# A change to a kernel

A Trainium2 kernel in Tile. Each change is traced through the code before it is run; then its result is given, and at the end why.

## The reference

~~~python
import numpy as np
import jax
import jax.numpy as jnp
def _softmax(x, axis=-1):
    return jax.nn.softmax(x, axis=axis)
def _gelu(x):
    return jax.nn.gelu(x, approximate=True)
def _silu(x):
    return jax.nn.silu(x)
def _sigmoid(x):
    return jax.nn.sigmoid(x)
def _layernorm(x, axis=-1, eps=1e-5):
    m = jnp.mean(x, axis=axis, keepdims=True)
    v = jnp.var(x, axis=axis, keepdims=True)
    return (x - m) / jnp.sqrt(v + eps)
def _scatter_add(tgt, idx, src, axis=0):
    return tgt.at[idx].add(src)
def _segment_sum(src, seg, n):
    return jax.ops.segment_sum(src, seg, n)
kernel_name = 'mk_adj_resnorm_d2_adj_512_0f5a5e'
def setup_inputs(seed: int = 0):
    np.random.seed(seed)
    _w = jnp.asarray
    def _rec_inputs():
        import jax
        import jax.numpy as jnp
        _gk = jax.random.key(seed)
        x = -0.0002928 + 1 * jax.random.normal(jax.random.fold_in(_gk, 1), (2708, 512), jnp.float32)
        _a = jax.random.bernoulli(jax.random.fold_in(_gk, 2), 0.00295421, (2708, 2708))
        _a = jnp.logical_or(_a, jnp.eye(2708, dtype=bool))
        _af = _a.astype(jnp.float32)
        _af = _af * jax.random.uniform(jax.random.fold_in(_gk, 3), (2708, 2708), jnp.float32, 0.05, 1)
        adj = _af
        return x, adj
    x, adj = _rec_inputs()
    def _L0_gnn_setup():
        import jax, jax.numpy as jnp
        import numpy as np
        N = 8192
        DIN = 512
        DOUT = 512
        key = jax.random.key(seed)
        k1, k2, k3 = jax.random.split(key, 3)
        x = jax.random.normal(k1, (N, DIN), dtype=jnp.float32)
        adj = jax.random.uniform(k2, (N, N), dtype=jnp.float32)
        W = jax.random.normal(k3, (DIN, DOUT), dtype=jnp.float32) * (1.0 / np.sqrt(DIN))
        b = jnp.zeros((DOUT,), dtype=jnp.float32)
        return {'x': x, 'adj': adj, 'W': W, 'b': b}
    _L0_gnn_all = _L0_gnn_setup()
    _L0_gnn_in = {k: v for k, v in _L0_gnn_all.items() if k in ('W', 'b', )}
    del _L0_gnn_all
    def _L1_gnn_setup():
        import jax, jax.numpy as jnp
        import numpy as np
        N = 4096
        D = 512
        H = 4
        NEG = -10000000000.0
        ALPHA = 0.3
        key = jax.random.key(seed)
        ks = jax.random.split(key, 8)
        nodes = jax.random.normal(ks[0], (N, D), dtype=jnp.float32)
        adj = (jax.random.uniform(ks[1], (N, N)) < 0.01).astype(jnp.float32)
        adj = jnp.maximum(adj, jnp.eye(N, dtype=jnp.float32))
        s = 0.05
        W_node = jax.random.normal(ks[2], (D, D), dtype=jnp.float32) * s
        b_node = jnp.zeros((D,), dtype=jnp.float32)
        K = jax.random.normal(ks[3], (H, D, D), dtype=jnp.float32) * s
        A_self = jax.random.normal(ks[4], (H, D), dtype=jnp.float32) * s
        A_neigh = jax.random.normal(ks[5], (H, D), dtype=jnp.float32) * s
        return {'nodes': nodes, 'adj': adj, 'W_node': W_node, 'b_node': b_node, 'K': K, 'A_self': A_self, 'A_neigh': A_neigh, 'num_heads': H}
    _L1_gnn_all = _L1_gnn_setup()
    _L1_gnn_in = {k: v for k, v in _L1_gnn_all.items() if k in ('W_node', 'b_node', 'K', 'A_self', 'A_neigh', )}
    del _L1_gnn_all
    return {
        "x": x,
        "adj": adj,
        "L0_gnn_W": _L0_gnn_in["W"],
        "L0_gnn_b": _L0_gnn_in["b"],
        "L1_gnn_W_node": _L1_gnn_in["W_node"],
        "L1_gnn_b_node": _L1_gnn_in["b_node"],
        "L1_gnn_K": _L1_gnn_in["K"],
        "L1_gnn_A_self": _L1_gnn_in["A_self"],
        "L1_gnn_A_neigh": _L1_gnn_in["A_neigh"],
    }
def reference(x, adj, L0_gnn_W, L0_gnn_b, L1_gnn_W_node, L1_gnn_b_node, L1_gnn_K, L1_gnn_A_self, L1_gnn_A_neigh):
    import jax
    import jax.numpy as jnp
    def _L0_gnn_ref(x, adj, W, b):
        import jax, jax.numpy as jnp
        import numpy as np
        N = 8192
        DIN = 512
        DOUT = 512
        rowsum = adj.sum(axis=1)
        d_inv_sqrt = jnp.where(rowsum > 0, rowsum ** (-0.5), 0.0)
        normalized_adj = d_inv_sqrt[:, None] * adj * d_inv_sqrt[None, :]
        support = normalized_adj @ x
        out = support @ W + b
        return jax.nn.relu(out)
    def _L1_gnn_ref(nodes, adj, W_node, b_node, K, A_self, A_neigh, num_heads):
        import jax, jax.numpy as jnp
        import numpy as np
        N = 4096
        D = 512
        H = 4
        NEG = -10000000000.0
        ALPHA = 0.3
        x = nodes @ W_node + b_node
        feats = jnp.einsum('nd,hdf->hnf', x, K)
        s = jnp.einsum('hnf,hf->hn', feats, A_self) + jnp.einsum('hnf,hf->hn', feats, A_neigh)
        s = jnp.where(s > 0, s, ALPHA * s)
        logits = s[:, :, None] + NEG * (1.0 - adj)[None]
        attn = jax.nn.softmax(logits, axis=-1)
        out = jnp.einsum('hij,hjf->hif', attn, feats)
        out = jnp.mean(out, axis=0)
        return jax.nn.relu(out)
    x = _layernorm(x + _L0_gnn_ref(x, adj, L0_gnn_W, L0_gnn_b), axis=-1)
    x = _layernorm(x + _L1_gnn_ref(x, adj, L1_gnn_W_node, L1_gnn_b_node, L1_gnn_K, L1_gnn_A_self, L1_gnn_A_neigh, 4), axis=-1)
    return x
~~~

## The kernel

This version passes the check below. Parts that the changes do not touch are left out, as marked.

~~~python
from contextlib import ExitStack
import concourse.bass as bass
import concourse.tile as tile
from concourse import mybir
from concourse.ap import dram_disjoint_views
from concourse.masks import make_identity
from concourse._compat import with_exitstack
F32 = mybir.dt.float32
I32 = mybir.dt.int32
U32 = mybir.dt.uint32
BF16 = mybir.dt.bfloat16
AF = mybir.ActivationFunctionType
ALU = mybir.AluOpType
AX = mybir.AxisListType
P = 128
# ... lines 16 to 20 left out
EARLY = 18
NLATE = 4
DIRECT = 1
ROOTS_AT = 8
# ... lines 25 to 28 left out
def tile_two_graph_layers(
    ctx: ExitStack,
    tc: tile.TileContext,
    x: bass.AP,
    adj: bass.AP,
    W: bass.AP,
    b: bass.AP,
    W_node: bass.AP,
    b_node: bass.AP,
    K: bass.AP,
    out: bass.AP,
):
    nc = tc.nc
    N, D = x.shape
    H = K.shape[0]
    ND = D // P
    NB = -(-N // P)
    T = 3
    CUT = [0, 7 * P, 14 * P, N]
    NL = 2 * T
    NR = N // P + 2 + NLATE
    NS = N // P
    GROUPS = [0, 4, 12, NB]
    def rows(ib):
        return min(P, N - ib * P)
# ... lines 54 to 57 left out
    def load(t, src, ib, queue=None):
        for lo, hi, r0 in parts(ib):
            (queue or nc.sync).dma_start(out=t[lo:hi], in_=src[r0 + lo : r0 + hi, :])
    def store(dst, t, ib, queue=None):
        for lo, hi, r0 in parts(ib):
            (queue or nc.sync).dma_start(out=dst[r0 + lo : r0 + hi, :], in_=t[lo:hi])
# ... lines 64 to 67 left out
    const = ctx.enter_context(tc.tile_pool(name="const", bufs=1))
    small = ctx.enter_context(tc.tile_pool(name="small", bufs=4))
    dram = ctx.enter_context(tc.tile_pool(name="dram", bufs=1, space=bass.MemoryType.DRAM))
    m_sb = const.tile([P, ND, D], F32, name="m_sb")
    b_3 = const.tile([T, D], BF16, name="b_3")
    c_3 = const.tile([T, D], BF16, name="c_3")
    v_d = dram.tile([N, D], F32, name="v_d")
    u_e = dram.tile([EARLY * P, D], F32, name="u_e")
    u_d = dram.tile([N - EARLY * P, D], F32, name="u_d")
    h_d = dram.tile([N // P * P, D], F32, name="h_d")
    out_views = dram_disjoint_views(out, NLATE + 1)
    ident = const.tile([P, P], F32, name="ident")
    make_identity(nc, ident)
    half_neg = const.tile([P, 8], F32, name="half_neg")
    nc.gpsimd.memset(half_neg, -0.5)
    below = const.tile([T, T - 1], F32, name="below")
# ... lines 84 to 94 left out
    ones = const.tile([P, 1], F32, name="ones")
    nc.gpsimd.memset(ones, 1.0)
    sums = const.tile([P, NB], F32, name="sums")
    dinv = const.tile([P, NB], F32, name="dinv")
    aii = const.tile([P, NB], F32, name="aii")
    vals = const.tile([P, NB, T, 8], F32, name="vals")
    ats = const.tile([P, NB, T, 8], U32, name="ats")
    cols = const.tile([P, NB, T, FOUND], U32, name="cols")
    scaled = const.tile([P, NB, T, FOUND], F32, name="scaled")
    self_d = const.tile([P, NB], F32, name="self_d")
    flag = const.tile([P, NB], F32, name="flag")
    idx = const.tile([P, NB], U32, name="idx")
    bad = const.tile([P, 2 * NB + 3], F32, name="bad")
    tot = const.tile([P, NR], F32, name="tot")
    nms = const.tile([P, NR], F32, name="nms")
    sqs = const.tile([P, NR], F32, name="sqs")
    rss = const.tile([P, NR], F32, name="rss")
    nbs = const.tile([P, NR], F32, name="nbs")
    sds = const.tile([P, NR], F32, name="sds")
    vrs = const.tile([P, NR], F32, name="vrs")
# ... lines 115 to 130 stand in the diff
    for t in (tot, nms, sqs):
        nc.vector.memset(t, 1.0)
    nc.vector.memset(dinv, 1.0)
    before = const.tile([P, P], BF16, name="before")
    every = const.tile([P, P], BF16, name="every")
    place = const.tile([P, P], F32, name="place")
    minus_place = const.tile([P, P], F32, name="minus_place")
    slots = const.tile([P, 2 * P], BF16, name="slots")
    slot_no = const.tile([P, T, 2], F32, name="slot_no")
    third = const.tile([P, T, 1], F32, name="third")
    count_1 = const.tile([P, 1, FOUND], F32, name="count_1")
    own_row = const.tile([P, NB], F32, name="own_row")
    REST = FOUND - DIRECT
    W_REC = 2 + 5 * REST
    packed = const.tile([P, NB, T, W_REC], BF16, name="packed")
    about = const.tile([P, NB, 5], BF16, name="about")
# ... lines 147 to 157 left out
    nc.gpsimd.affine_select(
        out=own_row[:, NS:], in_=own_row[:, NS:], compare_op=ALU.is_ge, fill=0.0, base=N - full - 1,
        pattern=[[0, NB - NS]], channel_multiplier=-1,
# ... lines 161 to 174 left out
    p_acc = main.enter_context(tc.tile_pool(name="p_acc", bufs=3, space=bass.MemoryType.PSUM))
    p_po = main.enter_context(tc.tile_pool(name="p_po", bufs=2, space=bass.MemoryType.PSUM))
    p_one = main.enter_context(tc.tile_pool(name="p_one", bufs=1, space=bass.MemoryType.PSUM))
    hE = main.enter_context(tc.tile_pool(name="hE", bufs=1))
    NE = 8
    h_early = hE.tile([P, NE, D], F32, name="h_early")
# ... lines 181 to 183 left out
    def turn(src, pr, copy):
        ps = p_one.tile([P, ND, P], F32, name="tp")
        for f in range(ND):
            nc.tensor.transpose(ps[:, f, :pr], src[:pr, f * P : (f + 1) * P], ident[:pr, :pr])
        sT = turned.tile([P, ND, P], F32, name="sT", bufs=2)
        copy(sT[:, :, :pr], ps[:, :, :pr])
        return sT
    def times(sT, pr, wt, row_3=None, po=None):
        if po is None:
            po = p_po.tile([P, D], F32, name="po")
        if row_3 is not None:
            start_from(po, pr, row_3)
        for f in range(ND):
            nc.tensor.matmul(
                po[:pr], sT[:, f, :pr], wt[:, f, :], start=(f == 0 and row_3 is None), stop=(f == ND - 1)
            )
        return po
    def stir(n):
# ... lines 202 to 209 stand in the diff
        nc.vector.tensor_copy(dst, left)
    def start_from(ps, pr, row_3):
        nc.tensor.matmul(ps[:pr], every[:T, :pr], row_3, start=True, stop=False)
    def root(dst, src, own=None):
        pr, w = src.shape[0], src.shape[1]
        if own is not None:
            nc.gpsimd.tensor_tensor(src, src, own, op=ALU.add)
        pos = small.tile([P, 2], F32, name="pos")[:pr, :w]
        nc.gpsimd.tensor_scalar(pos, src, 0.0, None, op0=ALU.is_gt)
        nc.gpsimd.tensor_scalar(dst, src, TINY, None, op0=ALU.max)
        nc.gpsimd.tensor_tensor(dst, dst, half_neg[:pr, :w], op=ALU.pow)
        nc.gpsimd.tensor_tensor(dst, dst, pos, op=ALU.mult)
    blocks_a = {}
    scanned = [0]
    n_loaded = [0]
    slot = [0]
    def next_slot(shape):
        t = apool.tile([P, N], F32, name=f"a{slot[0] % SLOTS}")
        slot[0] += 1
        if shape is not None:
            t = t[:, : ND * D].rearrange("p (c d) -> p c d", c=ND)
        return t
    def feed_at():
        return feed[0] - 1 if feed else NB
    def load_blocks():
        while n_loaded[0] < min(NB, scanned[0] + SLOTS, feed_at()):
            i = n_loaded[0]
            blocks_a[i] = next_slot(None)
            load(blocks_a[i], adj, i)
            n_loaded[0] += 1
    def sum_rows(ib):
        pr = rows(ib)
        nc.scalar.activation(
            blocks_a[ib][:pr], blocks_a[ib][:pr], AF.Copy, accum_out=sums[:pr, ib : ib + 1]
        )
    def under_0(ib):
        pr = rows(ib)
        nc.scalar.activation(
            blocks_a[ib][:pr], blocks_a[ib][:pr], AF.Relu, scale=-1.0, accum_out=bad[:pr, NB + ib : NB + ib + 1]
        )
    def diagonal(ib):
        pr = rows(ib)
        sub = blocks_a[ib][:pr, ib * P : ib * P + pr]
        nc.gpsimd.affine_select(
            out=sub, in_=sub, compare_op=ALU.not_equal, fill=0.0, base=0, pattern=[[1, pr]], channel_multiplier=-1
        )
    def find(ib, t):
        pr = rows(ib)
        part = blocks_a[ib][:pr, CUT[t] : CUT[t + 1]]
# ... lines 259 to 274 left out
        ps = p_po.tile([P, D], F32, name="po")
        nc.tensor.matmul(ps[:, : n * T], before, cb.rearrange("p n c -> p (n c)"), start=True, stop=True)
        bases[lo] = ps[:, : n * T].rearrange("p (n c) -> p n c", c=T), cb
    def pack_2(lo, hi):
# ... lines 279 to 289 left out
        nc.vector.tensor_mul(self_d[:, lo:hi], aii[:, lo:hi], dinv[:, lo:hi])
# ... lines 291 to 297 left out
        left = search.tile([P, n, T, REST], F32, name="left")
        nc.vector.tensor_copy(pk[:, :, :, 2, :], V)
        nc.vector.tensor_sub(left, V, pk[:, :, :, 2, :])
        nc.vector.tensor_copy(pk[:, :, :, 3, :], left)
        nc.vector.tensor_sub(pk[:, :, :, 4, :], left, pk[:, :, :, 3, :])
# ... lines 303 to 372 left out
    def search_next():
        ib, t = finds.pop(0)
        find(ib, t)
        if t == T - 1:
            if own:
                passes.append(ib)
# ... lines 379 to 381 left out
            load_blocks()
# ... lines 383 to 388 left out
    def last_group():
        pack_3(GROUPS[2], NB)
        nc.vector.memset(flag[: N - full, NS:], 1.0)
        flags = dl["flags"] = search.tile([P, NB], BF16, name="flags")
        nc.vector.tensor_copy(flags, flag)
    def search_for(i):
        load_blocks()
        while i not in blocks_a:
            search_next()
    search = main.enter_context(tc.tile_pool(name="search", bufs=1, side="right"))
    s_pool = main.enter_context(tc.tile_pool(name="s_pool", bufs=1, side="right"))
    lists_p = search
    pool2 = main.enter_context(tc.tile_pool(name="pool2", bufs=1, side="right"))
# ... lines 402 to 413 stand in the diff
            nc.sync.dma_start(out=km, in_=K[0].rearrange("(c p) e -> p c e", p=P))
            nc.sync.dma_start(out=b_col, in_=b_node.rearrange("(e p) -> p e", p=P))
        else:
            nc.gpsimd.dma_start(out=km, in_=K[k].rearrange("(c p) e -> p c e", p=P), accum_op=ALU.add)
    def turn_weight(e):
# ... lines 419 to 447 stand in the diff
    load_x(feed.pop(0))
    stir(14)
    pos_w = {}
    v_pair = []
    def value(i):
        pr = rows(i)
        if not i % 2:
            v_pair[:] = [pool2.tile([P, 2, D], F32, name=("vs", "xr")[i // 2 % 2], bufs=2)]
        vt = v_pair[0][:, i % 2, :]
        nc.scalar.activation(vt[:pr], pos_w.pop(i)[:pr], AF.Copy, scale=dinv[:pr, i : i + 1])
        if i >= NB - 4:
            store(v_d, vt, i, nc.gpsimd if i < NB - 3 else nc.sync)
        elif i % 2:
# ... lines 461 to 473 stand in the diff
            load_x(feed.pop(0))
        if i + 1 < NB:
            search_for(i + 1)
# ... lines 477 to 496 stand in the diff
        for _ in range(0 if i == NB - 1 else 2 if i else 1):
            if finds[0][0] <= i:
                search_next()
        if i == 11:
            group(0)
        elif i in (13, 14):
            hot(i - 13)
        elif i in (15, 16):
            enlist(i - 15)
            listed(i - 15)
        elif i == NB - 2:
# ... lines 508 to 512 left out
    h_of = {}
    CHUNKS = [c for t in range(T) for c in (("d", t, 0), ("l", 2 * t), ("l", 2 * t + 1))]
# ... lines 515 to 517 left out
        return ib in BY_VECTOR and CHUNKS[c][0] == "d" and (ib >= FREE or c > 0)
    def by_scalar(ib, c):
        return ib < 18 and (ib >= FREE or CHUNKS[c][1] < 4)
    def fetch(t, pr, ap, src):
        nc.gpsimd.indirect_dma_start(
            out=t[:pr], out_offset=None, in_=src, in_offset=bass.IndirectOffsetOnAxis(ap=ap, axis=0)
        )
    ring = [0]
    def row_space():
        ring[0] += 1
        if late is not None and ring[0] % 2:
            return late.tile([P, D], F32, name="g2", bufs=12)
        return g_pool.tile([P, D], F32, name="g", bufs=12)
    def fetch_chunk(ib, c):
        kind, t = CHUNKS[c][:2]
        g = gs[ib, c] = row_space()
# ... lines 534 to 538 left out
    def small_matrix(ib, c):
# ... lines 540 to 544 left out
        if kind == "d":
            r = CHUNKS[c][2]
            nc.scalar.activation(
                s[:pr, :pr], ident[:pr, :pr], AF.Copy, scale=scaled[:pr, ib, t, r : r + 1]
            )
        else:
            _, val, minus_row, minus_val = lists[ib]
            if by_scalar(ib, c):
# ... lines 553 to 556 left out
                nc.scalar.activation(
                    s[:, :pr], s[:, :pr], AF.Relu, scale=minus_val[:, t : t + 1], bias=val[:, t : t + 1]
# ... lines 559 to 563 left out
    def add_chunk(ib, c):
# ... lines 565 to 573 left out
        if first:
            acc[ib] = p_acc.tile([P, D], F32, name="acc")
            if bias_on_pe(ib):
                start_from(acc[ib], pr, b_3)
# ... lines 578 to 585 left out
    def load_own(ib):
        if ib < NS and not ib % 2:
            hi = min(ib + 2, NS)
            vs = pool2.tile([P, 2, D], F32, name="vs", bufs=2)
            xr = pool2.tile([P, 2, D], F32, name="xr", bufs=2)
            nc.sync.dma_start(out=vs[:, : hi - ib], in_=many(v_d, ib, hi))
            nc.sync.dma_start(out=xr[:, : hi - ib], in_=many(x, ib, hi))
            for k in range(ib, hi):
                own[k] = vs[:, k - ib, :], xr[:, k - ib, :]
    def bias_on_pe(ib):
        return ib < 12
    def own_term(ib):
        pr = rows(ib)
        vs = own[ib][0]
        if bias_on_pe(ib):
            if ib in BY_VECTOR:
                nc.scalar.activation(vs[:pr], vs[:pr], AF.Copy, scale=self_d[:pr, ib : ib + 1])
# ... lines 603 to 606 left out
    def norm_1(n, pr, t, ac, vs, xr):
# ... lines 608 to 616 left out
        if n >= ROOTS_AT:
            nc.vector.tensor_scalar(nms[:pr, n : n + 1], tot[:pr, n : n + 1], -1.0 / D, None, op0=ALU.mult)
        return n, pr, t, xr
    def centred(n, pr, t, junk):
        s = slice(n, n + 1)
        if n < ROOTS_AT:
            spread(n, pr, t, junk)
        else:
            nc.scalar.activation(junk[:pr], t[:pr], AF.Square, bias=nms[:pr, s], accum_out=sqs[:pr, s])
# ... lines 626 to 629 left out
    def spread(n, pr, t, junk):
        s = slice(n, n + 1)
        nc.scalar.activation(nms[:pr, s], tot[:pr, s], AF.Copy, scale=-1.0 / D)
        nc.scalar.activation(junk[:pr], t[:pr], AF.Square, bias=nms[:pr, s], accum_out=sqs[:pr, s])
        nc.scalar.activation(sqs[:pr, s], sqs[:pr, s], AF.Copy, scale=1.0 / D, bias=EPS)
    def norm_2(lo, hi):
        s = slice(lo, hi)
        nc.gpsimd.tensor_tensor(rss[:, s], sqs[:, s], half_neg[:, : hi - lo], op=ALU.pow)
    def root_1(lo, hi):
        s = slice(lo, hi)
        nc.scalar.activation(sds[:, s], sqs[:, s], AF.Sqrt, scale=1.0 / D, bias=eps_1)
        nc.vector.tensor_scalar(vrs[:, s], sqs[:, s], 1.0 / D, EPS, op0=ALU.mult, op1=ALU.add)
    def root_2(lo, hi):
        s = slice(lo, hi)
        nc.vector.reciprocal(rss[:, s], sds[:, s])
        nc.vector.tensor_mul(vrs[:, s], vrs[:, s], rss[:, s])
        nc.vector.scalar_tensor_tensor(vrs[:, s], vrs[:, s], -0.5, rss[:, s], op0=ALU.mult, op1=ALU.mult)
        nc.vector.scalar_tensor_tensor(rss[:, s], vrs[:, s], 1.5, rss[:, s], op0=ALU.add, op1=ALU.mult)
        if hi - lo > 1:
            nc.vector.tensor_mul(nbs[:, s], nms[:, s], rss[:, s])
    def norm_3(n, pr, t):
        nc.scalar.activation(
            t[:pr], t[:pr], AF.Identity, bias=nbs[:pr, n : n + 1], scale=rss[:pr, n : n + 1]
        )
    def norm_v(n, pr, t):
        nc.vector.tensor_scalar(
            t[:pr], t[:pr], nms[:pr, n : n + 1], rss[:pr, n : n + 1], op0=ALU.add, op1=ALU.mult
        )
    def space(ib):
        if ib not in h_of:
            h_of[ib] = h_early[:, ib, :] if ib < NE else h_late[:, ib - NE, :]
        return h_of[ib]
    H_ENDS = [4, NE, 12, 16, 19, 20, NS]
    def h_part(lo, hi):
        return h_early[:, lo:hi, :] if hi <= NE else h_late[:, lo - NE : hi - NE, :]
# ... lines 665 to 669 left out
    def turn_h(ib):
        hTs[ib] = turn(space(ib), P if ib == L else rows(ib), nc.scalar.copy)
    products_u = {}
    def u_product(ib):
        pr = P if ib == L else rows(ib)
        on_pe = searching[0]
        products_u[ib] = times(hTs.pop(ib), pr, m_sb, c_3 if on_pe else None), on_pe
    u_pair = []
    def u_store(ib):
        pr = P if ib == L else rows(ib)
        if ib == L:
            ut = dl["u"]
        else:
            if ib >= EARLY - 1:
                ut = row_space()
            else:
                if not ib % 2:
                    u_pair[:] = [pool2.tile([P, 2, D], F32, name="ut", bufs=1)]
                ut = u_pair[0][:, ib % 2, :]
        po, on_pe = products_u.pop(ib)
        if on_pe:
            nc.scalar.copy(ut[:pr], po[:pr])
        else:
            nc.vector.tensor_add(ut[:pr], po[:pr], c_bc[:pr])
        if ib < EARLY - 1:
            if ib % 2 or ib == EARLY - 2:
                lo = ib - ib % 2
                nc.sync.dma_start(out=many(u_e, lo, ib + 1), in_=u_pair[0][:, : ib + 1 - lo])
# ... lines 698 to 704 stand in the diff
        return search.tile([P, NB], F32, name="col", bufs=8)
    searching = [True]
    agenda = {}
    def at(n, f):
        agenda.setdefault(n, []).append(f)
    def largest():
        tops = dl["tops"] = search.tile([P, NB, T + 1], F32, name="qr")
        at = dl["at_top"] = search.tile([P, NB, T + 1], F32, name="left")
        nc.vector.tensor_copy(tops[:, :, :T], vals[:, :, :, 0])
        nc.vector.tensor_copy(tops[:, :, T], aii)
        nc.vector.tensor_copy(at[:, :, :T], cols[:, :, :, 0])
        nc.vector.tensor_copy(at[:, :, T], own_row)
# ... lines 717 to 720 left out
    def largest_2():
        tops, at, nxt, best = (dl.pop(k) for k in ("tops", "at_top", "nxt", "best"))
# ... lines 723 to 726 left out
        nc.vector.tensor_mul(at, at, is_top)
        j = dl["j"] = search.tile([P, NB], F32, name="largest")
        nc.vector.tensor_reduce(j, at, axis=AX.X, op=ALU.max)
# ... lines 730 to 749 left out
        ps = dl["ps_l"] = p_po.tile([P, D], F32, name="po")
# ... lines 751 to 753 left out
        ps = dl.pop("ps_l")
# ... lines 755 to 770 left out
    def list_3():
        told = dl["told_l"] = late.tile([P, NB, 5], BF16, name="told_l")
        left = col()
        nc.vector.tensor_copy(told[:, :, :2], about[:, :, :2])
        nc.vector.tensor_copy(told[:, :, 2], dinv)
        nc.vector.tensor_sub(left, dinv, told[:, :, 2])
        nc.vector.tensor_copy(told[:, :, 3], left)
        nc.vector.tensor_sub(told[:, :, 4], left, told[:, :, 3])
# ... lines 779 to 792 left out
        for ib in range(NB):
# ... lines 794 to 816 left out
    def rank_1():
# ... lines 818 to 824 left out
        nc.vector.tensor_scalar(is_late, dl["j"], float(EARLY * P), None, op0=ALU.is_ge)
        nc.vector.tensor_scalar(free, flag, -1.0, 1.0, op0=ALU.mult, op1=ALU.add)
        nc.vector.tensor_mul(kind[:, 1, :], is_late, free)
    def rank_1b():
        ps = dl["ps"] = p_po.tile([P, D], F32, name="po")
        both = dl["kind"].rearrange("p a b -> p (a b)")
        nc.tensor.matmul(ps[:, : 2 * NB], before, both, start=True, stop=True)
        nc.tensor.matmul(ps[:, 3 * NB : 5 * NB], every, both, start=True, stop=True)
    PAD = 16
    def rank_2():
        ps = dl["ps"]
# ... lines 836 to 848 left out
    def rank_2b():
        ps, incl = dl["ps"], dl["incl"]
        total = ps[:, 3 * NB : 5 * NB].rearrange("p (a b) -> p a b", a=2)
        for a, cap in ((0, CAP), (1, NLATE * P)):
            at = 2 * NB + a
            nc.vector.tensor_scalar(bad[:, at : at + 1], incl[:, a, PAD + NB - 1 :], float(cap), None, op0=ALU.is_gt)
# ... lines 855 to 862 left out
        for k in range(2, NLATE):
# ... lines 864 to 869 left out
    def rank_2c():
        seg = dl["seg"]
        which = late.tile([P, NB, NLATE + 1], BF16, name="which")
        for k in range(NLATE):
# ... lines 874 to 876 left out
        nc.vector.tensor_copy(which[:, :, NLATE], dl["kind"][:, 0, :])
        told = dl["told"] = late.tile([P, NB, 5 * (NLATE + 1)], BF16, name="told")
        shape = [P, NB, NLATE + 1, 5]
# ... lines 880 to 885 left out
    def rank_3b():
        dl["ls"] = tell(dl["told"], (NLATE + 1) * 5)
    def rank_4():
        K = NLATE + 1
# ... lines 890 to 895 left out
        dl.update(read=to_read, sheet=t, row=row)
    def rank_5():
        K = NLATE + 1
# ... lines 899 to 903 left out
        nc.vector.tensor_scalar(other, t[:, :, 4], float(-N), float(N), op0=ALU.mult, op1=ALU.add)
        nc.vector.tensor_add(other, other, row)
        nc.vector.tensor_copy(to_put, other)
        top, first = col()[:, :K], col()[:, :K]
        nc.vector.scalar_tensor_tensor(top, t[:, :, 2], float(P), t[:, :, 3], op0=ALU.mult, op1=ALU.add)
        nc.vector.tensor_copy(top_l, top)
        top_d = search.tile([P, K], U32, name="top_d")
        own_d = search.tile([P, NB], U32, name="own_d")
        put_d = search.tile([P, 1], U32, name="put_d")
        def among_others(dst, src, space):
            nc.vector.tensor_scalar(space, src, float(EARLY * P), float(N), op0=ALU.is_lt, op1=ALU.mult)
            nc.vector.scalar_tensor_tensor(dst, src, float(-EARLY * P), space, op0=ALU.add, op1=ALU.add)
        among_others(top_d, top, first)
        among_others(put_d, other[:, NLATE:], first[:, :1])
        own = col()
        nc.vector.scalar_tensor_tensor(own, flag, float(N), own_row, op0=ALU.mult, op1=ALU.add)
        nc.vector.tensor_copy(put_own, own)
        among_others(own_d, own, col())
        dl.update(put=to_put, top=top_l, top_d=top_d, own=put_own, own_d=own_d, put_d=put_d)
        at = slice(2 * NB + 2, 2 * NB + 3)
        nc.vector.tensor_reduce(bad[:, at], aii, axis=AX.X, op=ALU.min)
        nc.vector.tensor_scalar(bad[:, at], bad[:, at], 0.0, None, op0=ALU.is_lt)
    def listed_a():
        dl["a"] = late.tile([P, N], F32, name="l_a")
        fetch(dl["a"], P, dl["read_l"], adj[:, :])
# ... lines 929 to 931 left out
    def listed_v(jb):
        if jb < NB and not jb % L_V:
            t = late.tile([P, L_V, D], F32, name="l_v", bufs=2)
            hi = min(jb + L_V, NS)
            if hi > jb:
                nc.sync.dma_start(out=t[:, : hi - jb], in_=many(v_d, jb, hi))
            if jb + L_V > NS:
                load(t[:, NS - jb, :], v_d, NS)
# ... lines 940 to 942 left out
    def listed_turn(k):
        js = range(k * FOUR, min((k + 1) * FOUR, NB))
        n = len(js)
        ps = p_po.tile([P, D], F32, name="po").rearrange("p (n c) -> p n c", n=FOUR)
# ... lines 947 to 951 left out
        if kr < P:
            nc.scalar.copy(t[:kr, n - 1], ps[:kr, n - 1])
            n -= 1
        nc.scalar.copy(t[:, :n], ps[:, :n])
# ... lines 956 to 968 left out
    def listed_norm():
        t = h_of[L] = late.tile([P, D], F32, name="l_h")
        dl["u"] = late.tile([P, D], F32, name="l_u")
        nc.vector.scalar_tensor_tensor(t, dl["acc"], dl["d"], b_bc, op0=ALU.mult, op1=ALU.add)
        nc.vector.scalar_tensor_tensor(
            t, t, 0.0, dl["x"], op0=ALU.max, op1=ALU.add, accum_out=tot[:, L : L + 1]
        )
        squares(L, P, t, dl["x"])
    def put(t, dst, rows_at, n=N):
        nc.gpsimd.indirect_dma_start(
            out=dst,
            out_offset=bass.IndirectOffsetOnAxis(ap=rows_at, axis=0),
            in_=t,
            in_offset=None,
            bounds_check=n - 1,
            oob_is_err=False,
        )
    ys = {}
    y_fetched = set()
    def y_fetch(n):
# ... lines 989 to 991 left out
        ys[n] = row_space()
        fetch_some(ys[n], idx[:, n : n + 1], u_e[:, :], EARLY * P)
    def fetch_some(t, at, src, n):
        nc.gpsimd.indirect_dma_start(
            out=t,
            out_offset=None,
            in_=src,
            in_offset=bass.IndirectOffsetOnAxis(ap=at, axis=0),
            bounds_check=n - 1,
            oob_is_err=False,
        )
    def y_1(n):
        t = h_of[n]
        nc.vector.scalar_tensor_tensor(t, ys[n], 0.0, t, op0=ALU.max, op1=ALU.add, accum_out=tot[:, n : n + 1])
        squares(n, P, t, ys.pop(n))
    def y_3(n):
        (norm_3 if n % 3 else norm_v)(n, P, h_of[n])
    ENDS = [4, NE, 12, 16, 19, NS]
    n_pieces = NS + 13
# ... lines 1011 to 1014 left out
    for hi in ENDS:
        for n in range(lo, hi):
            early_y[n].append(lambda n=n: y_fetch(n))
            early_y[n + 6].append(lambda n=n: y_1(n))
        early_y[hi + 7].append(lambda lo=lo, hi=hi: root_1(lo, hi))
        early_y[hi + 8].append(lambda lo=lo, hi=hi: root_2(lo, hi))
        for n in range(lo, hi):
            early_y[hi + 9 + n - lo].append(lambda n=n: y_3(n))
        early_y[hi + 8 + hi - lo].append(lambda lo=lo, hi=hi: out_store(lo, hi))
# ... lines 1024 to 1028 left out
    def y_ahead(k):
        nexts = [n for n in range(NS) if n not in y_fetched][:k]
        for n in nexts:
            y_fetch(n)
    def late_h(k):
        h_of[L + 1 + k] = row_space()
        fetch(h_of[L + 1 + k], P, dl["read"][:, k : k + 1], h_d[:, :])
    late = h_late = b_bc = c_bc = None
    chunks = [(ib, c) for ib in range(NS) for c in range(len(CHUNKS))]
    C = len(CHUNKS)
    fetched, formed = [0], [0]
    in_turn = [(0, c) for c in range(6)] + [(1, c) for c in range(4)] + [(0, c) for c in range(6, C)]
    in_turn += [k for k in chunks if k not in in_turn]
    def fetch_until(n):
        while fetched[0] < min(n, len(chunks)) and in_turn[fetched[0]][0] in lists:
            fetch_chunk(*in_turn[fetched[0]])
            fetched[0] += 1
    def form_until(n):
        while formed[0] < min(n, len(chunks)) and chunks[formed[0]][0] in lists:
            small_matrix(*chunks[formed[0]])
# ... lines 1049 to 1059 stand in the diff
    plan = {
        (0, 4): [lambda: pack_1b(GROUPS[2], NB)],
        (0, 6): [last_group],
        (0, 8): [list_1],
        (1, 1): [list_2],
        (1, 2): [lambda: pack_2(GROUPS[2], NB)],
        (1, 4): [list_3, lambda: lanes(0, dl["lane"])],
        (1, 6): [lambda: lanes(1, dl["lane"])],
        (1, 8): [list_4],
        (2, 1): [list_5],
# ... lines 1070 to 1080 left out
        (5, 8): [rank_4],
        (6, 2): [rank_5],
    }
    LISTED_AT, LISTED_STEP = 2 * C + 6, 3
    hot_next = 2
    listing = {}
    products_l = list(range(NB))
    found_at = None
    def normed(b):
        k = slice(b, b + 1)
# ... lines 1091 to 1119 stand in the diff
        pr = rows(ib)
        for c in range(C):
            n = ib * C + c
            form_until(n + 11)
            fetch_until(n + (9 if n < 14 else 11) + (0 if found_at is None else min(11, max(0, 2 * (ib - found_at - 3)))))
            add_chunk(ib, c)
            group_of = max(g for g in GROUPS if g <= hot_next)
            if (
                c in (0, 5)
                and hot_next < NS
                and hot_next <= ib + (2 if c == 0 else 4)
                and group_of in starts
                and (group_of < GROUPS[2] or (found_at is not None and (found_at + 1, 3) < (ib, c)))
            ):
                hot(hot_next)
                listing[n + 4] = lambda k=hot_next: enlist(k)
                listing[n + 6] = lambda k=hot_next: listed(k)
# ... lines 1137 to 1144 stand in the diff
                under_0(passes.pop(0))
            if c == 2 and not finds and found_at is None:
                pack_1(GROUPS[2], NB)
                searching[0] = False
                found_at = ib
# ... lines 1150 to 1155 stand in the diff
                f()
            if found_at is not None and products_l:
                k = n - found_at * C - LISTED_AT
                if k >= 0 and k % (FOUR * LISTED_STEP) == 0:
                    listed_turn(k // (FOUR * LISTED_STEP))
                if k >= 2 and (k - 2) % LISTED_STEP == 0:
                    listed_product(products_l.pop(0))
                    if not products_l:
                        after_listed(n)
            if n >= GO_AT + 2 and (n - GO_AT) % 4 != 3 and n < len(chunks) - 3:
                pieces_y(1)
        if not finds and not passes and late is None:
            read.close()
            late = main.enter_context(tc.tile_pool(name="late", bufs=1))
            h_late = late.tile([P, NS - NE, D], F32, name="h_late")
            b_bc = late.tile([P, D], F32, name="b_bc")
            nc.sync.dma_start(out=b_bc, in_=bass.AP(tensor=b.tensor, offset=b.offset, ap=[[0, P], [1, D]]))
            c_bc = late.tile([P, D], F32, name="c_bc")
            po = p_po.tile([P, D], F32, name="po")
            nc.tensor.matmul(po, every[:T], c_3, start=True, stop=True)
            nc.scalar.copy(c_bc, po)
        if ib == 11:
            nc.sync.dma_start(out=many(u_e, EARLY - 1, EARLY), in_=h_part(0, 1))
            nc.sync.dma_start(out=many(u_d, 0, NS - EARLY), in_=h_part(1, 1 + NS - EARLY))
# ... lines 1180 to 1186 stand in the diff
    centred(*args)
# ... lines 1188 to 1212 stand in the diff
            ys[n] = row_space()
        k = NLATE if n == L else n - L - 1
        fetch_some(ys[n], dl["top_d"][:, k : k + 1], u_d[:, :], N - EARLY * P)
    half = (len(order) + 1) // 2
    first, second = order[:half], order[half:]
    def rows_out(n):
        k = NLATE if n == L else n - L - 1
        put(h_of[n], out_views[k], dl["put"][:, k : k + 1])
    pieces_y(14)
    bad1 = small.tile([P, 1], F32, name="bad1")
# ... lines 1223 to 1228 left out
    root_1(min(first), max(first) + 1)
    for n in second:
        y_1(n)
        if n == second[0]:
            root_2(min(first), max(first) + 1)
            for k in first:
                y_3(k)
    root_1(second[0], second[-1] + 1)
    for n in first:
        rows_out(n)
    root_2(second[0], second[-1] + 1)
# ... lines 1240 to 1246 left out
    with tc.If(any_bad > 0):
        dense_layers(tc, x, adj, W, m_sb, b, every[:T], c_3, ident, half_neg, out, NB, rows)
def dense_layers(tc, x, adj, W, m_sb, b, every_3, c_3, ident, half_neg, out, NB, rows):
    nc = tc.nc
    N, D = x.shape
    ND = D // P
    with (
        tc.tile_pool(name="dense", bufs=1) as pool,
        tc.tile_pool(name="d_t", bufs=2, space=bass.MemoryType.PSUM) as d_t,
        tc.tile_pool(name="d_z", bufs=2, space=bass.MemoryType.PSUM) as d_z,
    ):
# ... lines 1258 to 1260 left out
        w_sb = pool.tile([P, ND, D], F32, name="dw")
        nc.sync.dma_start(out=w_sb, in_=W.rearrange("(c p) e -> p c e", p=P))
        b_bc = pool.tile([P, D], F32, name="db")
        nc.sync.dma_start(out=b_bc, in_=bass.AP(tensor=b.tensor, offset=b.offset, ap=[[0, P], [1, D]]))
        c_bc = pool.tile([P, D], F32, name="dc")
        ps = d_z.tile([P, D], F32, name="dz")
        nc.tensor.matmul(ps, every_3, c_3, start=True, stop=True)
# ... lines 1268 to 1270 left out
        def load_a(ib):
            a = pool.tile([P, N], F32, name="da")
            nc.sync.dma_start(out=a[: rows(ib)], in_=adj[span(ib), :])
# ... lines 1274 to 1278 left out
        def times(t, pr, wt):
            ps = d_z.tile([P, D], F32, name="dz")
            for f in range(ND):
                nc.tensor.transpose(ps[:, f * P : f * P + pr], t[:pr, f * P : (f + 1) * P], ident[:pr, :pr])
            tT = pool.tile([P, ND, P], F32, name="dtT")
            for f in range(ND):
                nc.vector.tensor_copy(tT[:, f, :pr], ps[:, f * P : f * P + pr])
            po = d_z.tile([P, D], F32, name="dz")
            for f in range(ND):
                nc.tensor.matmul(po[:pr], tT[:, f, :pr], wt[:, f, :], start=(f == 0), stop=(f == ND - 1))
            return po
        def product(a, pr, right):
            z = d_z.tile([P, D], F32, name="dz")
            for jb in range(NB):
# ... lines 1293 to 1296 left out
                nc.scalar.copy(eT[:kr, :pr], ps[:kr, :pr])
                nc.tensor.matmul(z[:pr], eT[:kr, :pr], right[:kr, jb, :], start=(jb == 0), stop=(jb == NB - 1))
            return z
        def norm(t, pr, dst):
            st = pool.tile([P, 6], F32, name="dst")
# ... lines 1302 to 1307 left out
            nc.vector.tensor_scalar(dst, t[:pr], mv[:pr, 0:1], rs[:pr], op0=ALU.subtract, op1=ALU.mult)
        for ib in range(NB):
# ... lines 1310 to 1320 left out
        for ib in range(NB):
            pr = rows(ib)
            a, xt = load_a(ib), load_x(ib)
            z = product(a, pr, v)
# ... lines 1325 to 1329 left out
            norm(t, pr, h[:pr, ib, :])
        for ib in range(NB):
# ... lines 1332 to 1338 left out
            nc.scalar.activation(a[:pr], a[:pr], AF.Exp, bias=mx[:pr], scale=1.0, accum_out=es[:pr])
            nc.vector.reciprocal(es[:pr], es[:pr])
            z = product(a, pr, h)
# ... lines 1342 to 1347 left out
            norm(t, pr, t[:pr])
            nc.sync.dma_start(out=out[span(ib), :], in_=t[:pr])
_INS = ["x", "adj", "L0_gnn_W", "L0_gnn_b", "L1_gnn_W_node", "L1_gnn_b_node", "L1_gnn_K"]
_OUTS = [((2708, 512), "float32")]
def kernel(**inputs):
# ... lines 1353 to 1358 left out
    arrays, args = {}, []
    for name in _INS:
        a = _np.ascontiguousarray(inputs[name])
        arrays[f"in_{name}_dram"] = a
        args.append(nc.dram_tensor(f"in_{name}_dram", a.shape, _mybir.dt.from_np(a.dtype), kind="ExternalInput").ap())
    for i, (shape, dtype) in enumerate(_OUTS):
        dt = _mybir.dt.from_np(_np.dtype(dtype))
        args.append(nc.dram_tensor(f"out_{i}_dram", shape, dt, kind="ExternalOutput").ap())
    with _tile.TileContext(nc) as tc:
        tile_two_graph_layers(tc, *args)
    r = _run(nc, [arrays], core_ids=[0])
    return r.results[0]["out_0_dram"]
~~~

## The check

Each version is built for the chip and then run in the instruction-level simulator with its race detector on. The run must end, and the outputs must be finite and agree with the reference within bounds. A version can fail by a data race, a semaphore race, a deadlock, NaN or inf, wrong values, a read of memory that it has not written, or a refusal by the build. The simulator fills memory that was never written with NaN and refuses most reads of bytes that still belong to an earlier tile. Tile gives a tile its slot at its first write; tiles of one tag take their slots in the order in which the code first writes them, while other ready work may be reordered; a deadlock over slots is found when the kernel is built.

## Change 1, to the kernel above

~~~diff
--- before.py
+++ after.py
@@ -115,16 +115,11 @@
     eps_1 = const.tile([P, 1], F32, name="eps_1")
     nc.gpsimd.memset(eps_1, EPS)
     bad_i = const.tile([1, 1], I32, name="bad_i")
+    bad_i_f = const.tile([1, 1], F32, name="bad_i_f")
     nc.vector.memset(sums, 1.0)
     nc.vector.memset(aii, 0.0)
     full = (N // P) * P
-    nc.sync.dma_start(
-        out=aii[:, : N // P], in_=bass.AP(tensor=adj.tensor, offset=adj.offset, ap=[[N + 1, P], [P * (N + 1), N // P]])
-    )
-    nc.sync.dma_start(
-        out=aii[: N - full, N // P :],
-        in_=bass.AP(tensor=adj.tensor, offset=adj.offset + full * (N + 1), ap=[[N + 1, N - full], [1, 1]]),
-    )
+    nc.scalar.copy(bad_i_f, eps_1[:1])
     nc.vector.memset(vals, 0.0)
     nc.vector.memset(ats, 0)
     nc.vector.memset(bad, 0.0)
@@ -202,8 +197,7 @@
         ps = p_po.tile([P, D], F32, name="po")
         for _ in range(n):
             nc.tensor.transpose(ps[:, :P], ident, ident)
-    def pieces(dst, left):
-        piece = wpool.tile([T, D], BF16, name="piece_3", bufs=1)
+    def pieces(dst, left, piece):
         for k in range(1, T):
             nc.vector.tensor_copy(piece, left)
             nc.vector.scalar_tensor_tensor(left, piece, below[:, k - 1 : k], left, op0=ALU.mult, op1=ALU.add)
@@ -402,12 +396,13 @@
     setup = ExitStack()
     wpool = setup.enter_context(tc.tile_pool(name="wpool", bufs=1, side="right"))
     turned = pool2
-    b_col = wpool.tile([P, ND], F32, name="b_col")
+    b_col = small.tile([P, ND], F32, name="b_col", bufs=1)
     w_sb = wpool.tile([P, ND, D], F32, name="w_sb")
     xs = {}
     feed = list(range(NB))
     w_node = m_sb
-    wT, km = h_early[:, :ND, :], h_early[:, ND : 2 * ND, :]
+    km = h_early[:, ND : 2 * ND, :]
+    wT = pool2.tile([P, 2, D], F32, name="ut", bufs=1), h_early[:, 2:4, :]
     def m_load(k):
         if k == 0:
             nc.sync.dma_start(out=w_node, in_=W_node.rearrange("(c p) e -> p c e", p=P))
@@ -419,29 +414,34 @@
         ps = p_po.tile([P, D], F32, name="po")
         for d in range(ND):
             nc.tensor.transpose(ps[:, d * P : (d + 1) * P], w_node[:, d, e * P : (e + 1) * P], ident)
-        nc.scalar.activation(wT[:, e, :], ps, AF.Copy, scale=1.0 / H)
+        nc.scalar.activation(wT[e // 2][:, e % 2, :], ps, AF.Copy, scale=1.0 / H)
     def weights(d):
         ps = p_po.tile([P, D], F32, name="po")
         for e in range(ND):
-            nc.tensor.matmul(ps, wT[:, e, d * P : (d + 1) * P], km[:, e, :], start=(e == 0), stop=(e == ND - 1))
+            nc.tensor.matmul(ps, wT[e // 2][:, e % 2, d * P : (d + 1) * P], km[:, e, :], start=(e == 0), stop=(e == ND - 1))
         nc.scalar.copy(m_sb[:, d, :], ps)
     b_e = []
     def bias_1():
         ps = p_po.tile([P, D], F32, name="po")
         for e in range(ND):
             nc.tensor.matmul(ps[:T], b_e[e], km[:, e, :], start=(e == 0), stop=(e == ND - 1))
-        c_row = wpool.tile([T, D], F32, name="row_3")
+        both = pool2.tile([P, 2, D], F32, name="ut", bufs=1)
+        c_row = both[:T, 0, :]
         nc.scalar.copy(c_row, ps[:T])
-        return c_row
+        return c_row, both[:T, 1, : D // 2].bitcast(BF16)
     def b_columns():
+        b_all = small.tile([P, ND, T], F32, name="b_e", bufs=1)
         for e in range(ND):
-            t = wpool.tile([P, T], F32, name="b_e", bufs=ND)
+            t = b_all[:, e, :]
             nc.gpsimd.tensor_scalar(t, ident[:, :T], 0.0, 1.0 / H, op0=ALU.mult, op1=ALU.add)
             nc.gpsimd.tensor_scalar(t, t, b_col[:, e : e + 1], None, op0=ALU.mult)
             b_e.append(t)
     def load_x(i):
         xs[i] = wpool.tile([P, D], F32, name="x", bufs=6)
         load(xs[i], x, i)
+    blocks_a[0] = next_slot(None)
+    load(blocks_a[0], adj, 0)
+    n_loaded[0] = 1
     load_x(feed.pop(0))
     for f in range(ND):
         nc.sync.dma_start(out=w_sb[:, f, :], in_=W[f * P : (f + 1) * P, :])
@@ -461,13 +461,20 @@
             nc.gpsimd.dma_start(out=many(v_d, i - 1, i + 1), in_=v_pair[0])
         if i == 0:
             nc.gpsimd.dma_start(out=u_d[full - EARLY * P :, :], in_=vt[: N - full])
-    M_AT = (3, 7, 10, 13)
+    M_AT = (19, 21)
     b_row = wpool.tile([T, D], F32, name="row_3")
     nc.sync.dma_start(out=b_row, in_=bass.AP(tensor=b.tensor, offset=b.offset, ap=[[0, T], [1, D]]))
-    pieces(b_3, b_row)
+    load_blocks()
+    nc.sync.dma_start(
+        out=aii[:, : N // P], in_=bass.AP(tensor=adj.tensor, offset=adj.offset, ap=[[N + 1, P], [P * (N + 1), N // P]])
+    )
+    nc.sync.dma_start(
+        out=aii[: N - full, N // P :],
+        in_=bass.AP(tensor=adj.tensor, offset=adj.offset + full * (N + 1), ap=[[N + 1, N - full], [1, 1]]),
+    )
+    diagonal(0)
+    sum_rows(0)
     xT = {0: turn(xs.pop(0), rows(0), nc.scalar.copy)}
-    search_for(0)
-    diagonal(0)
     for i in range(NB):
         pr = rows(i)
         if feed:
@@ -477,20 +484,19 @@
             diagonal(i + 1)
             xT[i + 1] = turn(xs.pop(i + 1), rows(i + 1), nc.scalar.copy)
         pos_w[i] = times(xT.pop(i), pr, w_sb, po=p_acc.tile([P, D], F32, name="acc"))
-        sum_rows(i)
+        if i:
+            sum_rows(i)
         root(dinv[:pr, i : i + 1], sums[:pr, i : i + 1], aii[:pr, i : i + 1])
         if i:
             value(i - 1)
+        if i == 5:
+            pieces(b_3, b_row, wpool.tile([T, D], BF16, name="piece_3"))
         if i in M_AT:
             m_load(M_AT.index(i))
-        if 10 <= i < 10 + ND:
-            turn_weight(i - 10)
-        elif i == 14:
+        if 18 <= i:
+            turn_weight(i - 18)
+        if i == 20:
             b_columns()
-        elif i == NB - 2:
-            c_row = bias_1()
-        elif i == NB - 1:
-            pieces(c_3, c_row)
         if i == NB - 2:
             pack_1(GROUPS[1], GROUPS[2])
             pack_1b(GROUPS[1], GROUPS[2])
@@ -698,7 +704,7 @@
         elif ib == EARLY - 1:
             put(ut, u_e[:, :], dl["own"][:, ib : ib + 1], EARLY * P)
         elif ib != L:
-            put(ut, u_d[:, :], dl["own_d"][:, ib : ib + 1], N - EARLY * P)
+            return ut
     L = NS
     dl = {}
     def col():
@@ -1049,11 +1055,14 @@
             formed[0] += 1
     form_until(C)
     value(NB - 1)
-    for d in range(ND // 2):
-        weights(d)
     fetch_until(11)
     load_own(0)
     load_own(1)
+    for e in range(ND):
+        at(20 + e, lambda e=e: weights(e))
+    at(2, lambda: m_load(2))
+    at(6, lambda: m_load(3))
+    at(24, lambda: pieces(c_3, *bias_1()))
     for _ in range(6):
         search_next()
     own_term(0)
@@ -1091,29 +1100,39 @@
         nc.scalar.activation(nbs[:, k], nms[:, k], AF.Copy, scale=rss[:, k])
         norm_3(b, P, space(b))
         store_h(b + 1)
+    kept = []
     def after(n, b, args):
-        e = max(0, min(7, 15 - b))
-        s = -1 if b == EARLY - 1 else 0
-        at(n + 1 + s + min(2, e), lambda: centred(*args))
+        if b == EARLY - 1:
+            when = (0, 1, 2, 3, 6, 8, 10)
+        else:
+            e = max(0, min(3, 11 - b))
+            when = (1 + min(1, e), 2 + min(2, e), 4 + min(2, e), 6 + e, 8 + e, 11 + e, 13 + e)
+        if b == 0:
+            when = when[:5] + (17, 19)
+        center, r_1, r_2, norm, turned_at, product, stored = (n + k for k in when)
+        at(center, lambda: centred(*args))
         if b >= ROOTS_AT:
-            at(n + 2 + s + min(3, e), lambda: root_1(b, b + 1))
-        at(n + 3 + s + min(4, e), lambda: norm_2(b, b + 1) if b < ROOTS_AT else root_2(b, b + 1))
-        at(n + 3 + s + min(6, e), lambda: normed(b))
-        if b < NS - 1:
-            at(n + 5 + s + e, lambda: turn_h(b))
-            at(n + 7 + s + e, lambda: u_product(b))
-        if b < NS - 2:
-            at(n + 9 + s + e, lambda: u_store(b))
+            at(r_1, lambda: root_1(b, b + 1))
+        at(r_2, lambda: norm_2(b, b + 1) if b < ROOTS_AT else root_2(b, b + 1))
+        at(norm, lambda: normed(b))
+        at(turned_at, lambda: turn_h(b))
+        at(product, lambda: u_product(b))
+        if b < EARLY:
+            at(stored, lambda: u_store(b))
+        elif b < NS - 2:
+            at(stored, lambda: kept.append((b, u_store(b))))
+    def put_late(ib, ut):
+        put(ut, u_d[:, :], dl["own_d"][:, ib : ib + 1], N - EARLY * P)
     def after_listed(n):
         at(n + 2, listed_norm)
-        at(n + 3, lambda: root_1(L, L + 1))
-        at(n + 5, lambda: root_2(L, L + 1))
-        at(n + 5, lambda: norm_v(L, P, h_of[L]))
-        at(n + 6, lambda: turn_h(L))
-        at(n + 8, lambda: u_product(L))
-        at(n + 10, lambda: u_store(L))
-    SET_AT = (EARLY - 1) * C + 12
-    GO_AT = EARLY * C + 9
+        at(n + 4, lambda: root_1(L, L + 1))
+        at(n + 6, lambda: root_2(L, L + 1))
+        at(n + 6, lambda: norm_v(L, P, h_of[L]))
+        at(n + 9, lambda: turn_h(L))
+        at(n + 12, lambda: u_product(L))
+        at(n + 15, lambda: u_store(L))
+    SET_AT = EARLY * C + 7
+    GO_AT = EARLY * C + 11
     at(SET_AT, lambda: put(dl["u"], u_e[:, :], dl["put"][:, NLATE:], EARLY * P))
     at(GO_AT + 1, lambda: put(dl["u"], u_d[:, :], dl["put_d"], N - EARLY * P))
     for ib in range(NS):
@@ -1137,8 +1156,6 @@
                 hot_next += 1
             if n in listing:
                 listing.pop(n)()
-            if ib == 0 and c in (5, 8):
-                weights(2 if c == 5 else 3)
             if finds and c in ((1, 4, 7) if ib in (0, 1, 2, 4, 6) else (1, 5)):
                 search_next()
             if passes and (c == 4 or (c == 7 and (not finds or len(passes) > 1))):
@@ -1150,6 +1167,8 @@
             if found_at is not None:
                 for f in plan.pop((ib - found_at, c), []):
                     f()
+            if c == 4:
+                load_own(ib + 2)
             if c == 6 and ib + 1 < NS:
                 own_term(ib + 1)
             for f in agenda.pop(n, []):
@@ -1180,7 +1199,6 @@
         args = norm_1(ib, pr, space(ib), acc.pop(ib), *own.pop(ib))
         if ib < NS - 1:
             after(n + 1, ib, args)
-        load_own(ib + 2)
     assert not finds and not listing and not plan and not products_l and hot_next == NS
     assert not {n for n in agenda if n < len(chunks)}
     ib = NS - 1
@@ -1188,25 +1206,26 @@
     for n in sorted(agenda):
         for f in agenda.pop(n):
             f()
-    u_store(ib - 1)
-    y_ahead(3)
+    y_ahead(4)
     root_1(ib, ib + 1)
     pieces_y(1)
     root_2(ib, ib + 1)
     norm_v(ib, P, space(ib))
+    kept.append((ib - 1, u_store(ib - 1)))
     store_h(NS)
-    stir(40)
+    stir(8)
     turn_h(ib)
     pieces_y(1)
     u_product(ib)
-    y_ahead(4)
     pieces_y(3)
     y_ahead(NS)
-    u_store(ib)
+    ys[L] = row_space()
+    fetch_some(ys[L], dl["top"][:, NLATE:], u_e[:, :], EARLY * P)
+    kept.append((ib, u_store(ib)))
+    for k in kept:
+        put_late(*k)
     for k in range(NLATE):
         late_h(k)
-    ys[L] = row_space()
-    fetch_some(ys[L], dl["top"][:, NLATE:], u_e[:, :], EARLY * P)
     order = [L + 1, L + 2, L] + list(range(L + 3, L + 1 + NLATE))
     for n in order:
         if n != L:
~~~

### Trace

1. Hunks in order.
 - Setup: adds `bad_i_f` [1,1] written by `nc.scalar.copy` from `eps_1`; the two `aii` DMAs leave this place.
 - `pieces` takes its BF16 `piece` from the caller.
 - `b_col` moves to `small`. `wT` becomes a pair: pool2 tag `ut` (bufs=1) and `h_early[:, 2:4, :]`. `km` stays `h_early[:, 4:8, :]`.
 - `turn_weight`, `weights` index `wT[e // 2][:, e % 2]`. `bias_1` uses a new `ut` tile. `b_columns` uses one `b_e` tile. Block 0 of `adj` is loaded early.
 - `M_AT` becomes (19, 21); `aii` DMAs come after `load_blocks()`; `diagonal(0)` moves ahead of the first `turn`, and `sum_rows(0)` moves ahead of the loop.
 - Main loop: `pieces(b_3, ...)` at i == 5, `turn_weight(i - 18)` from i = 18, `b_columns()` at 20; the end-of-loop bias work is gone.
 - `u_store` returns `ut` for blocks past EARLY - 1.
 - Agenda: `weights` at 20..23, `m_load(2)` at 2, `m_load(3)` at 6, `pieces(c_3, *bias_1())` at 24.
 - `after`, `after_listed`, `SET_AT`, `GO_AT` retimed; `load_own(ib + 2)` moves to c == 4.
 - Tail: `kept`, `put_late`, `ys[L]`, `stir(8)`, `y_ahead(4)` reordered.

2. `bad_i_f`: the source `eps_1[:1]` is written by `nc.gpsimd.memset(eps_1, EPS)` just above, both are SBUF [1,1] F32. ScalarE may do a copy. Closed.

3. `aii`: is it read before its DMAs? The memset to 0.0 stays first. The first printed reader is `root(dinv..., sums..., aii[:pr, i : i + 1])` in the loop at i = 0, after both DMAs in program order. Closed.

4. Block 0: `blocks_a[0] = next_slot(None)` and its load run before the loop, with `n_loaded[0] = 1`, so `load_blocks` goes on at 1 and the slot counter is 1 as well. `diagonal(0)` then `sum_rows(0)` touch it once each; the loop calls `sum_rows(i)` only `if i:`. The sum over the block excludes the diagonal, and `root` adds `own` on Pool. Same arithmetic as before. Closed.

5. `b_3`: `pieces(b_3, b_row, ...)` at i == 5. `b_row` is a `row_3` tile in wpool; `bias_1` no longer takes a second one. Printed uses of `b_3` are in `start_from(acc[ib], pr, b_3)`, later. Closed.

6. The weight path, with numbers: N = 2708, so NB = ceil(2708/128) = 22 and i runs 0..21. Trips:
 - i = 17: neither branch.
 - i = 18: `if i in M_AT` is false since M_AT = (19, 21). `if 18 <= i: turn_weight(i - 18)` runs `turn_weight(0)`.
 - i = 19: `m_load(M_AT.index(19))` = `m_load(0)`, then `turn_weight(1)`.
 - i = 20: `turn_weight(2)`, `b_columns()`.
 - i = 21: `m_load(1)`, then `turn_weight(3)`.
 What does `turn_weight(0)` read? `nc.tensor.transpose(ps[:, d * P : (d + 1) * P], w_node[:, d, e * P : (e + 1) * P], ident)` with `w_node = m_sb`. Who writes m_sb before i = 18?

7. Writers of `m_sb` in the printed code: `nc.sync.dma_start(out=w_node, in_=W_node...)` inside `if k == 0` of `m_load`, and `nc.scalar.copy(m_sb[:, d, :], ps)` in `weights`. `m_load(0)` is called only at i = 19. `weights` is called from the agenda at n = 20..23, after the whole loop. No earlier call exists: before the change M_AT = (3, 7, 10, 13) put `m_load(0)` at i = 3 and the first turn at i = 10. Now the first turn is one trip ahead of the load.

8. Could Tile's reordering save it? Dependencies follow trace order: the transpose is traced as a read before the DMA write, so the DMA becomes a write after read and cannot supply the data. m_sb is in `const` with one slot and no writer before the four transposes. All four read columns 0..127 of never-written bytes. The only hidden place that could fill m_sb is an unseen line, but the earlier version needed no such fill. The fault stands.

9. If the read were let through, the NaN fill would pass through the transposes into `ps`. The read itself comes first.

10. `b_col` is loaded by `m_load(0)` at i = 19 and read by `b_columns()` at 20. Closed.

11. `km`: K[0] written at 19, then accumulate DMAs for k = 1 at i = 21, k = 2 at n = 2, k = 3 at n = 6. The Trainium skill allows DMA accumulate from GpSimd only and asks for a wait between accumulates of the same bytes; Tile sees the overlap on one tile. Read by `weights` from n = 20. Closed.

12. Lifetime of `wT`: the `ut` tile is last read by `weights(3)` at n = 23; `bias_1` takes the single slot at n = 24. With C = 9, block 0 ends at n = 8 and `after(9, 0, ...)` puts `u_product(0)` at 9 + 17 = 26 and its store at 28, after m_sb and `c_3`. `h_early[:, 2]` is first written for block 2 when chunk n = 26 is done, after n = 23. `h_early[:, 4:8]` is rewritten from n = 44, after `bias_1`. Block 1: `after(18, 1, ...)`, product at 18 + 11 = 29. Closed.

13. `bias_1` piece: `both[:T, 1, : D // 2].bitcast(BF16)` is 256 F32 words, 512 BF16, shape [T, 512], equal to `c_3`. Disjoint from `both[:T, 0, :]`. Closed.

14. `load_own(ib + 2)` at c == 4: for even ib it takes a second `vs`/`xr` buffer (bufs=2) while pair ib, ib+1 is held; the pair before was freed at the end of ib - 1. Closed.

15. Tail: `SET_AT` = 18*9 + 7 = 169, `GO_AT` = 173. Block 17 gives n + 1 = 162, stored at 172, before `pieces_y` at n >= 175. Kept tiles are blocks 18, 19 and 20, three row_space tiles from rings of 12, put after the remaining fetches from u_e. `ys[L]` still follows the u_e writes. The rotation of rings is partly in hidden lines, so nothing is claimed there.

16. Weighing: the one certain fault is `turn_weight(0)` at i = 18 reading m_sb before `m_load(0)` at i = 19. It holds on every schedule and precedes any other doubt. The forecast is a failure by reading memory that was never written; NaN is the second name for the same fault.

Verdict before the run: it reads memory that it has not written, or goes out of bounds (chance of passing: 3 in 100).

### Result

The version produced NaN or inf.

~~~text
NonfiniteError: po_894 has 65536 nan elements, 100%
~~~

## Trying a fix

Step 6 found this fault. `po_894`, 65536 = 128 × 512 elements, fits the `ps` of `turn_weight(0)`, all four transposes of unwritten `m_sb`, and step 9 named the NaN. `m_load(0)` must precede i = 18; moving only the first entry of `M_AT` keeps the late weight path.

~~~diff
--- before.py
+++ after.py
@@ -462,5 +462,5 @@
         if i == 0:
             nc.gpsimd.dma_start(out=u_d[full - EARLY * P :, :], in_=vt[: N - full])
-    M_AT = (19, 21)
+    M_AT = (17, 21)
     b_row = wpool.tile([T, D], F32, name="row_3")
     nc.sync.dma_start(out=b_row, in_=bass.AP(tensor=b.tensor, offset=b.offset, ap=[[0, T], [1, D]]))
~~~

`m_load(0)` now runs at i = 17, so `W_node`, `K[0]` and `b_col` are written before the turns at 18 to 21 and `b_columns()` at 20. No tile or instruction is added, and printed code leaves `h_early[:, 4:8]` free at that trip. The remaining risk is a second fault behind the NaN: the retimed agenda or the kept row tiles in the tail. Their printed orders hold, so a pass is likely. Chance of passing: 82 in 100.

The patched version passed the check.

The pass bears out that the order of `m_load(0)` and `turn_weight(0)` was the fault in the simulator's run; the patched version was not run on a chip. The patch cures it, and the second entry, 21, stays. It gives up two trips of lateness of the `W_node`, `K[0]` and `b_col` loads. The try's "must precede i = 18" is too strict: 18 would do by trace order too, since `m_load` stands before `turn_weight` in the trip; no run tested that.

## Why change 1 failed

The rule that decides comes from the code and the check: a read traced before its write is not supplied by that write. Before the change the load at i = 3 stood ahead of the first turn at i = 10, which protected these lines. A chip (not run) would be harmed: it has no NaN fill, but would turn whatever bytes lay in `m_sb`, giving wrong weights.

The trace in hindsight. Steps 6 to 8 decided it. The cause was right, but the predicted form of the report was not: step 9's "The read itself comes first" and step 16's "a failure by reading memory that was never written" do not match the message, which reports NaN in a `po` tile. The unwritten bytes were let through as NaN, the second name that step 16 gave.

Step 12 is false in "product at 18 + 11 = 29". For b = 1, e = 3, so the product is at 18 + 14 = 32; 29 is `turn_h(1)`. The closing still holds, since 32 is after n = 24.

Step 14 is false in "the pair before was freed at the end of ib - 1". `norm_1` returns `xr`, and `centred(*args)` for block ib - 1 still writes it as `junk` at c == 1 or c == 2 of block ib, or at c == 0 where ib is 18. The closing holds, since `load_own(ib + 2)` is traced later, at c == 4.

Step 15 leaves the ring rotation to hidden lines. The failing run could not settle the run-time order and values in what steps 11 to 15 closed or left open, though the version had been built, so a deadlock over slots was already excluded; the pass of the patched version showed no second fault there.

To carry over. When a change moves the load of a buffer or its first use, find the place of each in trace order and check that the load is traced first; here trip 19 against trip 18.
